# A change to a kernel

A Trainium2 kernel in Tile. Each change is traced through the code before it is run; then its result is given, and at the end why.

## The inputs

The reference program's inputs, by name, type and shape:

~~~text
x: float32 [4, 256, 256]
ctx_512: float32 [4, 64, 64]
g_xattn: float32 [4]
g_ffn: float32 [4]
L0_xattn_Wq: float32 [2048, 256]
L0_xattn_w_kc_q: float32 [16, 128, 192]
L0_xattn_w_kc_kv: float32 [16, 128, 64]
L0_xattn_W_qr: float32 [16, 192, 64]
L0_xattn_W_kr: float32 [16, 64, 64]
L0_xattn_Wo: float32 [256, 2048]
L0_ffn_gate_w: float32 [16, 256]
L0_ffn_gate_b: float32 [16]
L0_ffn_w1: float32 [16, 176, 256]
L0_ffn_b1: float32 [16, 176]
L0_ffn_w2: float32 [16, 256, 176]
L0_ffn_b2: float32 [16, 256]
L0_ffn_w3: float32 [16, 176, 256]
L0_ffn_b3: float32 [16, 176]
L0_ffn_ws1: float32 [352, 256]
L0_ffn_bs1: float32 [352]
L0_ffn_ws2: float32 [256, 352]
L0_ffn_bs2: float32 [256]
L0_ffn_ws3: float32 [352, 256]
L0_ffn_bs3: float32 [352]
L1_xattn_Wq: float32 [2048, 256]
L1_xattn_w_kc_q: float32 [16, 128, 192]
L1_xattn_w_kc_kv: float32 [16, 128, 64]
L1_xattn_W_qr: float32 [16, 192, 64]
L1_xattn_W_kr: float32 [16, 64, 64]
L1_xattn_Wo: float32 [256, 2048]
L1_ffn_w1: float32 [1024, 256]
L1_ffn_b1: float32 [1024]
L1_ffn_w2: float32 [256, 1024]
L1_ffn_b2: float32 [256]
L2_xattn_Wq: float32 [256, 256]
L2_xattn_Wkv_expand: float32 [512, 64]
L2_xattn_Wout: float32 [256, 256]
L2_ffn_weight: float32 [256, 256]
L2_ffn_bias: float32 [256]
L3_xattn_Wq: float32 [256, 256]
L3_xattn_Wkv_expand: float32 [512, 64]
L3_xattn_Wout: float32 [256, 256]
L3_ffn_gate_w: float32 [256, 8]
L3_ffn_w_gate_up: float32 [8, 256, 1024]
L3_ffn_w_down: float32 [8, 512, 256]
L3_ffn_shared_gate_up: float32 [256, 1024]
L3_ffn_shared_down: float32 [512, 256]
~~~

## The kernel

This version passes the check below. Parts that the changes do not touch are left out, as marked.

~~~python
from contextlib import ExitStack
import numpy as np
import concourse.bass as bass
import concourse.tile as tile
from concourse import mybir
from concourse.masks import make_identity
from concourse._compat import with_exitstack
F32 = mybir.dt.float32
BF16 = mybir.dt.bfloat16
F16 = mybir.dt.float16
I32 = mybir.dt.int32
U32 = mybir.dt.uint32
AF = mybir.ActivationFunctionType
ALU = mybir.AluOpType
AX = mybir.AxisListType
P = 128
B, S, D = 4, 256, 256
T = B * S
NT = T // P
TH = 512
NG = T // TH
TPG = TH // P
L, DC = 64, 64
NH, DK, CQ, CQH, R = 16, 128, 192, 96, 64
NP = NH // 2
NQ = NH // 4
EPS = 1e-5
NEG = -1e30
LOWEST = -3e38
TAKEN = 3e38
ROUND = 12582912.0
E0, F0, FC0 = 16, 176, 88
X0 = E0 + 2
K0 = 6
E3, F3 = 8, 512
K3 = 2
def _blocks(experts, keep):
    return (T * keep + experts * (P - 1)) // P
NB0, NB3 = _blocks(E0, K0), _blocks(E3, K3)
SURE0, SURE3 = 55, 20
W0U = 4 * F0
W0, W3 = W0U + 2 * D, 4 * F3 + 4 * D
BIG = E3 * W3
X0W = E0 * W0
HALF = 16384
EARLY3 = 4
HIDDEN = EARLY3 * W3
C_SLOTS = 3
FIXED = 2 * DC + 8 + 2 * E0 + E0 + 8 + 2 * E3 + 4 + NB0 + 8 + 2 * NT + 1 + L + 2 + 1
FIXED16 = P + NB0 + P + E0 * E0
@with_exitstack
def tile_flamingo(ctx: ExitStack, tc: tile.TileContext, a: dict, out: bass.AP):
    nc = tc.nc
    const = ctx.enter_context(tc.tile_pool(name="const", bufs=1))
    sb = ctx.enter_context(tc.tile_pool(name="sb", bufs=2))
    dram = ctx.enter_context(tc.tile_pool(name="dram", bufs=1, space=bass.MemoryType.DRAM))
    psum = ctx.enter_context(tc.tile_pool(name="psum", bufs=2, space=bass.MemoryType.PSUM))
    def ps_mm():
        return psum.tile([P, 512], F32, tag="mm", name="mm", bufs=4)
    def ps_wide():
        return psum.tile([P, 2, 512], F32, tag="wide", name="wide", bufs=2)
    def t4(shape, name, dtype=F32):
        return sb.tile(shape, dtype, tag="t4", name=name, bufs=6)
    def region(tag, cols, name):
        return sb.tile([P, cols], F32, tag=tag, name=name, bufs=1)
    class Carver:
        def __init__(self, *regions):
            self.left = list(regions)
        def __call__(self, shape, dtype=F32):
            n = int(np.prod(shape[1:]))
            words = n if dtype in (F32, I32) else (n + 1) // 2
            i = next(i for i, r in enumerate(self.left) if r.shape[1] >= words)
            cut = self.left[i][: shape[0], :words]
            self.left[i] = self.left[i][:, words:]
# ... lines 75 to 81 left out
    def small(shape, name, bufs=3):
        return sb.tile(shape, F32, tag=name, name=name, bufs=bufs)
    kept: dict = {}
    copies = [0]
    def evacuate(dst, src):
        copies[0] += 1
        if copies[0] % 2:
            nc.scalar.copy(dst, src)
        else:
            nc.vector.tensor_copy(dst, src)
    stream = const.tile([P, NT, D], F32, tag="x", name="x")
    x = [stream[:, t, :] for t in range(NT)]
    big = const.tile([P, BIG], F32, tag="big", name="big")
    def load_x(t, engine):
        engine.dma_start(out=x[t], in_=a["x"][t * P : (t + 1) * P, :])
    for t in range(TPG):
        load_x(t, nc.scalar if t % 2 else nc.sync)
    ident = const.tile([P, P], F32, tag="ident", name="ident")
    make_identity(nc, ident)
    ones = const.tile([P, P], F32, tag="ones", name="ones")
    nc.gpsimd.memset(ones, 1.0)
    eps = const.tile([P, 1], F32, tag="eps", name="eps")
    nc.gpsimd.memset(eps, EPS)
    def output_bias(name, src):
        c = const.tile([P, D], F32, tag="b2", name=name)
        nc.gpsimd.dma_start(out=c[: src.shape[0]], in_=src)
        return c
    fixed = const.tile([P, FIXED], F32, tag="fixed", name="fixed")
    fixed16 = const.tile([P, FIXED16], F16, tag="fixed16", name="fixed16")
    left, left16 = [fixed], [fixed16]
    def take(n, pieces=left):
        cut, pieces[0] = pieces[0][:, :n], pieces[0][:, n:]
        return cut
# ... lines 115 to 121 left out
    block = take(NB0)
    full = take(8)
# ... lines 124 to 128 left out
    place = take(P, left16)
    block16 = take(NB0, left16)
    before = take(P, left16)
    upto = take(E0 * E0, left16).rearrange("p (e f) -> p e f", e=E0)
    ones16 = const.tile([P, P], F16, tag="ones16", name="ones16")
    causal16 = const.tile([P, L], BF16, tag="causal16", name="causal16")
    ident16 = const.tile([P, P], BF16, tag="ident16", name="ident16")
    bias_0 = const.tile([96, 2 * F0], BF16, tag="bias_0", name="bias_0")
    shared_is = const.tile([96, 2], BF16, tag="shared_is", name="shared_is")
    bd_k = const.tile([P, B, P], F32, tag="bd_k", name="bd_k")
    ctxT = const.tile([DC, B, 2, L], F32, tag="ctxT", name="ctxT")
    tg = const.tile([P, 8], F32, tag="tg", name="tg")
    def whole(src, parts=P):
        def load(w):
            nc.sync.dma_start(out=w[:parts, : src.shape[1]], in_=src)
        return load
    def halves(src, n):
        def load(w):
            nc.sync.dma_start(
                out=w[:, : n * src.shape[1]].rearrange("p (c f) -> p c f", c=n),
                in_=src.rearrange("(c p) f -> p c f", p=P),
            )
        return load
    def head_attention(layer, quant):
        def load(w):
            nc.sync.dma_start(out=w[:, :1024], in_=a[f"L{layer}_q_out"])
            nc.sync.dma_start(out=w[:DC, 1024:1536], in_=a[f"L{layer}_kv"])
            if quant:
                nc.sync.dma_start(
                    out=w[:, 1536:2048].rearrange("p (c d) -> p c d", c=2),
                    in_=a["L2_weight"].rearrange("(c p) d -> p c d", p=P),
                )
        return load
# ... lines 162 to 171 left out
    at = [0, 0]
    def issue(upto=C_SLOTS):
        while at[0] < len(loads) and at[0] - at[1] < upto:
            name, load = loads[at[0]]
            w = sb.tile([P, 2048], F32, tag="C", name=f"w_{name}", bufs=C_SLOTS)
            load(w)
            loaded[name] = w
            at[0] += 1
    def used(name):
        del loaded[name]
        at[1] += 1
        issue()
    def load_experts0(lo, hi):
        w = big[:, lo * W0 : hi * W0].rearrange("p (e n) -> p e n", n=W0)
        for name, parts, at, n in (("w13", P, 0, W0U), ("w2", FC0, W0U, 2 * D)):
            nc.sync.dma_start(
                out=w[:parts, :, at : at + n],
                in_=a[f"L0_{name}"][:, lo * n : hi * n].rearrange("p (e n) -> p e n", n=n),
            )
    def load_experts3(lo, hi, after=None):
        for e in range(lo, hi):
            w = big[:, e * W3 : (e + 1) * W3]
            for name, at, n in (("w_gate_up", 0, 2), ("w_down", 4 * F3, 4)):
                src = a[f"L3_{name}"][e]
                ld = nc.sync.dma_start(
                    out=w[:, at : at + n * src.shape[1]].rearrange("p (c f) -> p c f", c=n),
                    in_=src.rearrange("(c p) f -> p c f", p=P),
                )
                if after is not None:
                    tc.add_manual_dep(
                        ld.ins,
                        after.ins.name,
                        mybir.DependencyInfo(mybir.DependencyClass.Sync, mybir.DependencyReason.DATA),
                        reason="not beside the sums' loads",
                    )
# ... lines 207 to 222 left out
    context = sb.tile([P, 512], F32, tag="low", name="context", bufs=1)
    ctx2, kvr = (context[:, i * B * DC : (i + 1) * B * DC].rearrange("p (b d) -> p b d", b=B) for i in range(2))
    nc.sync.dma_start(out=ctx2.rearrange("p b d -> p (b d)"), in_=a["ctx"])
    b2_0 = const.tile([P, D], F32, tag="b2", name="b2_0")[:X0]
    nc.sync.dma_start(out=b2_0, in_=a["L0_b2"])
    def prepare():
        work = t4([P, 1024], "work")
# ... lines 230 to 244 left out
        ps = ps_mm()
# ... lines 246 to 249 left out
        ps = ps_mm()
# ... lines 251 to 254 left out
        bias_t = sb.tile([P, 512], F32, tag="low", name="bias_t", bufs=1)[:96, : 2 * F0]
# ... lines 256 to 264 left out
        for rows in (slice(32, 64), slice(64, 96), slice(64, 96)):
# ... lines 266 to 272 left out
        for sums in (*sums0, *sums3):
            zeroed(sums[T:], zeros)
        yield
    sums0 = [dram.tile([T + P, D], F32, tag=f"sums0{i}", name=f"sums0{i}") for i in range(2)]
    sums3 = [dram.tile([T + P, D], F32, tag="sums3", name="sums3")]
    def zeroed(rows, zeros):
        nc.sync.dma_start(out=rows.rearrange("(p r) d -> p (r d)", p=P), in_=zeros[:, : rows.shape[0] * D // P])
    def tiled(rows, layer):
        order = "(p t) d -> p t d" if layer == 0 else "(t p) d -> p t d"
        return rows[:T].rearrange(order, t=NT)
    def keep_rows(sums, layer):
        for t in range(NT):
            nc.sync.dma_start(out=tiled(sums, layer)[:, t, :], in_=x[t])
    def layernorm(g):
        mv = small([P, TPG, 2], "mv")
        for i in range(TPG):
            st = small([P, 6], "st")
            nc.vector.bn_stats(st, x[g * TPG + i])
            nc.vector.bn_aggr(mv[:, i, :], st)
        rstd = small([P, TPG], "rstd")
        nc.scalar.activation(rstd, mv[:, :, 1], AF.Sqrt, bias=eps)
        nc.vector.reciprocal(rstd, rstd)
        xn = []
        for i in range(TPG):
            n = sb.tile([P, D], F32, tag="xn", name="xn", bufs=6)
            nc.vector.tensor_scalar(
                n, x[g * TPG + i], mv[:, i, 0:1], rstd[:, i : i + 1], ALU.subtract, ALU.mult
            )
            xn.append(n)
        return xn
    def transposed(tiles, dtype=F32):
        xT = sb.tile([P, 2, TH], dtype, tag="xT", name="xT", bufs=2)
        for c in range(2):
            ps = ps_mm()
            for i, n in enumerate(tiles):
                nc.tensor.transpose(ps[:, i * P : (i + 1) * P], n[:, c * P : (c + 1) * P], ident)
            evacuate(xT[:, c, :], ps)
        return xT
    def normalised():
        out = []
        for g in range(NG):
            xn = layernorm(g)
            out.append((transposed(xn), xn))
        return out
    def mm2(ps, w, xT):
        for c in range(2):
            nc.tensor.matmul(ps, w(c), xT[:, c, :], start=(c == 0), stop=(c == 1))
    def exponentials(e, src):
        groups, n = e.shape[1], e.shape[2]
        mx = sb.tile([P, 16], F32, tag="mx", name="mx", bufs=3)[:, :groups]
        nc.vector.tensor_reduce(mx, src, AX.X, ALU.max)
        nc.vector.tensor_tensor(e, src, mx.unsqueeze(2).to_broadcast([P, groups, n]), ALU.subtract)
        nc.scalar.activation(e, e, AF.Exp)
    def weights(e):
        groups, n = e.shape[1], e.shape[2]
        sm = sb.tile([P, 16], F32, tag="sm", name="sm", bufs=3)[:, :groups]
        nc.vector.tensor_reduce(sm, e, AX.X, ALU.add)
        nc.vector.reciprocal(sm, sm)
        nc.gpsimd.tensor_tensor(e, e, sm.unsqueeze(2).to_broadcast([P, groups, n]), ALU.mult)
    def softmax_inplace(e, src):
        exponentials(e, src)
        weights(e)
    def transposed_pairs(e):
        aT = t4([P, NP, P], "attnT")
        ev = e.rearrange("p h l -> p (h l)")
        for half in range(2):
            ps = ps_mm()
            for i in range(4):
                pr = half * 4 + i
                nc.tensor.transpose(ps[:, i * P : (i + 1) * P], ev[:, pr * P : (pr + 1) * P], ident)
            nc.scalar.copy(aT[:, half * 4 : half * 4 + 4, :].rearrange("p i t -> p (i t)"), ps)
        return aT
    def gated_add(t, ps, gate):
        nc.vector.scalar_tensor_tensor(x[t], ps, gate, x[t], ALU.mult, ALU.add)
    def in_flight(scores, attend, gate):
        made, outs = {}, {}
        for i in range(NT + 3):
            if i < NT:
                made[i] = scores(i)
            if i >= 3:
                gated_add(i - 3, outs.pop(i - 3)[:, :D], gate)
            if 1 <= i <= NT:
                weights(made[i - 1])
            if 2 <= i < NT + 2:
                outs[i - 2] = attend(i - 2, made.pop(i - 2))
    def in_turn(n, first, second):
        pending = None
        for i in range(n):
            made = first(i)
            if pending is not None:
                second(i - 1, pending)
            pending = made
        second(n - 1, pending)
# ... lines 366 to 440 left out
    def fold_output(w_kv, parts):
        wvo = sb.tile([P, NP, D], F32, tag="wvo", name="wvo", bufs=1)
# ... lines 443 to 464 left out
    def at_once(steps):
        while True:
            try:
                next(steps)
            except StopIteration as end:
                return end.value
    def streamed(name, cols, n):
        return [
            lambda i=i: (loaded[f"{name}{i}"][:, :cols], n, lambda: used(f"{name}{i}")) for i in range(2)
        ]
    def latents():
        t = big[:, HALF:].rearrange("p (g r t) -> p g r t", g=NG, r=NP)
        return [t[:, g] for g in range(NG)]
    def latent_attend(qcT, wvo, gate, swapped=False):
        vos: dict = {}
        def values(b):
            v = region(("wqk", "weff")[b % 2], 2048, "vo").rearrange("p (q j o) -> p q j o", q=4, j=2)
            for r in range(2):
                pss = [ps_mm() for _ in range(2)]
                for a_ in range(2):
                    for j, ps in enumerate(pss):
                        rows = slice(j * DC, (j + 1) * DC)
                        nc.tensor.matmul(
                            ps[a_ * L : (a_ + 1) * L, :],
                            bd_k[rows, b, j * L : (j + 1) * L],
                            wvo[rows, 4 * r + a_ : 4 * r + a_ + 3 : 2, :],
                            start=True,
                            stop=True,
                        )
                for j, ps in enumerate(pss):
                    evacuate(v[:, 2 * r : 2 * r + 2, (1 - j) if swapped and b >= B // 2 else j, :], ps.rearrange("p (q o) -> p q o", q=2))
            vos[b] = v.rearrange("p q j o -> p (q j) o")
        def scores(t):
            g, i = divmod(t, TPG)
            if t % 2 == 0:
                values(t // 2)
            ps = ps_wide()
            for pr in range(NP):
                q, a_ = divmod(pr, 2)
                nc.tensor.matmul(
                    ps[:, q // 2, q % 2 * 256 : (q % 2 + 1) * 256].rearrange("p (j a l) -> p j a l", j=2, a=2)[:, :, a_, :],
                    qcT[g][:, pr, i * P : (i + 1) * P],
                    bd_k[:, t // 2, :],
                    start=True,
                    stop=True,
                )
            e = t4([P, NH, L], "attn")
            exponentials(e, ps.rearrange("p a (h l) -> p (a h) l", l=L))
            return e
        def attend(t, e):
            aT, vo = transposed_pairs(e), vos[t // 2]
            ps = ps_mm()
            for s in range(NP):
                nc.tensor.matmul(ps[:, :D], aT[:, s, :], vo[:, s, :], start=(s == 0), stop=(s == NP - 1))
            return ps
        in_flight(scores, attend, gate)
    def attention0(gate):
# ... lines 522 to 524 left out
        ring = region("weff", 2048, "rotated").rearrange("p (i s t) -> p i s t", i=2, s=2)
# ... lines 526 to 586 left out
        def finished(f, g):
            for up, ps in enumerate(sums.pop((f, g))):
                last.append(nc.scalar.copy(qcT[g][:, 2 * f + up, :], ps))
# ... lines 590 to 614 left out
        tc.add_manual_dep(
# ... lines 616 to 625 left out
    def fold1():
        w_qr = loaded["L1_qr"][:CQH].rearrange("q (s h r) -> q s h r", s=2, h=NH)
        inner = t4([P, NP, DK], "inner")
        for h8 in range(2):
            w_kcT = loaded[f"L1_qk{h8}"][:CQH].rearrange("q (h s k) -> q h s k", h=NP, s=2)
            ps = ps_mm()
            for i in range(4):
                for s in range(2):
                    for j in range(2):
                        nc.tensor.matmul(
                            ps[j * R : (j + 1) * R, i * DK : (i + 1) * DK],
                            w_qr[:, s, h8 * NP + 2 * i + j, :],
                            w_kcT[:, 2 * i + j, s, :],
                            start=(s == 0),
                            stop=(s == 1),
                        )
            evacuate(inner[:, h8 * 4 : h8 * 4 + 4, :].rearrange("r i k -> r (i k)"), ps)
            used(f"L1_qk{h8}")
            yield
        used("L1_qr")
        w_kr = loaded["L1_kv"][:, NH * DC : NH * DC + NP * DC].rearrange("r (i d) -> r i d", i=NP)
        folded = t4([DK, NP, 2, DC], "folded")
        pss = [ps_mm() for _ in range(2)]
        for i in range(NP):
            for j, ps in enumerate(pss):
                rows = slice(j * R, (j + 1) * R)
                nc.tensor.matmul(
                    ps[:, i * DC : (i + 1) * DC], inner[rows, i, :], w_kr[rows, i, :], start=True, stop=True
                )
        for j, ps in enumerate(pss):
            evacuate(folded[:, :, j, :], ps.rearrange("k (i d) -> k i d", i=NP))
        folded = folded.rearrange("k i j d -> k (i j) d")
        yield
        weff = region("weff", 2048, "weff").rearrange("p (c n) -> p c n", c=2)
        for h8 in range(2):
            w_q = loaded[f"L1_wq{h8}"].rearrange("k (h d) -> k h d", h=NP)
            for c in range(2):
                ps = ps_mm()
                for i in range(NP):
                    nc.tensor.matmul(
                        ps[:, i * DC : (i + 1) * DC],
                        w_q[:, i, c * P : (c + 1) * P],
                        folded[:, h8 * NP + i, :],
                        start=True,
                        stop=True,
                    )
                evacuate(weff[:, c, h8 * 512 : (h8 + 1) * 512], ps)
                if c:
                    used(f"L1_wq{h8}")
                yield
        wvo = yield from fold_output(loaded["L1_kv"][:, : NH * DC], streamed("L1_wo", 2048, NP))
        used("L1_kv")
        return weff, wvo
    def attention1(gate):
        weff, wvo = kept.pop("fold1")
        qcT = latents()
        xT = [transposed(layernorm(0))]
        for g in range(NG):
            for pr in range(NP):
                if g == 0 and pr == NP // 2:
                    xT.append(transposed(layernorm(1)))
                ps = ps_mm()
                mm2(ps, lambda c: weff[:, c, pr * P : (pr + 1) * P], xT[g])
                evacuate(qcT[g][:, pr, :], ps)
        latent_attend(qcT, wvo, gate)
    def keys_values(layer, kbd, vbd):
        w_kv = loaded[f"L{layer}"][:DC, 1024:1536]
        nc.gpsimd.memset(vbd, 0.0)
        kbd = kbd.rearrange("p (h b i l) -> p h b i l", h=2, b=B, i=4)
        vbd = vbd.rearrange("p (b r j d) -> p b r j d", b=B, r=NP, j=2)
        for half in range(2):
            ps = ps_mm()
            kT = ps[:, : B * L].rearrange("p (b l) -> p b l", b=B)
            nc.tensor.matmul(kT, w_kv[:, half * P : (half + 1) * P], ctxT[:, :, 0, :], start=True, stop=True)
            for b in range(B):
                nc.vector.tensor_tensor(
                    kbd[:, half, b],
                    kT[:, b : b + 1, :].to_broadcast([P, 4, L]),
                    which.unsqueeze(2).to_broadcast([P, 4, L]),
                    ALU.mult,
                )
        for b in range(B):
            ps = ps_mm()
            nc.tensor.matmul(
                ps[:, :D], ctxT[:, b].rearrange("d j l -> d (j l)"), w_kv[:, D : 2 * D], start=True, stop=True
            )
            psv = ps[:, :D].rearrange("p (r j d) -> p r j d", r=NP, j=2)
            for j in range(2):
                rows = slice(j * L, (j + 1) * L)
                evacuate(vbd[rows, b, :, j, :], psv[rows, :, j, :])
        return kbd, vbd
    def attention23(layer, gate, kbd, vbd):
# ... lines 718 to 720 left out
        products, qT = [], []
        for g in range(NG):
            xT = transposed(layernorm(g))
            pss = [ps_mm() for _ in range(2)]
# ... lines 725 to 727 left out
        for pss in products:
            q = sb.tile([P, 2, TH], F32, tag="xT", name="qT", bufs=2)
# ... lines 730 to 771 left out
        def attend(t, e):
# ... lines 773 to 784 left out
            cT = sb.tile([P, 2 * P], F32, tag="xn", name="ctxTok", bufs=6)
# ... lines 786 to 795 left out
    def keyed(layer, gate):
        if layer == 2:
            values = region("wqk", 2048, "values")
            kept[2] = keys_values(2, region("weff", 2048, "kbd2"), values[:, :1024])
            kept["values"] = values[:, 1024:]
        attention23(layer, gate, *kept.pop(layer))
        if layer == 2:
            kept[3] = keys_values(3, region("wvo", 2048, "kbd3"), kept.pop("values"))
    def chosen(xT, w, n, keep, bias, gate, extra, cut):
# ... lines 805 to 835 left out
        cw = sb.tile([P, NT, X0], F32, tag="cw", name="cw", bufs=1)[:, :, : n + extra]
# ... lines 837 to 849 left out
        return cw, gated, mask
    def placed(mask, n, keep, nb, stride, number, cut, keeping):
        order = [cut([P, NT, 8 + n]) for _ in range(2)]
        for o in order:
# ... lines 854 to 858 left out
        ps = ps_mm()
        pos_ps = ps[:, : (NT + 1) * n].rearrange("p (t e) -> p t e", e=n)
        nc.tensor.matmul(pos_ps, before, m16, start=True, stop=False)
        for j in range(1, NT + 1):
            nc.tensor.matmul(pos_ps[:, j:, :], ones16, m16[:, : NT + 1 - j, :], start=False, stop=(j == NT))
        step, at = 1, 0
# ... lines 865 to 907 left out
        hit = [cut([P, NT, P], F16) for _ in range(2)]
        val = [cut([P, NT, nb], F16) for _ in range(2)]
        ps = ps_mm()
        src = ps[:, :nb]
        for k in range(keep):
# ... lines 913 to 927 left out
            yield
        none = cut([P, nb])
        scatter = keeping([P, nb], I32)
        gather = keeping([P, nb], I32)
        nc.vector.tensor_scalar(none, src, 0.0, spare, ALU.is_equal, ALU.mult)
        nc.vector.scalar_tensor_tensor(scatter, src, -1.0, none, ALU.add, ALU.add)
        nc.vector.tensor_scalar(gather, scatter, T - 1, None, ALU.bitwise_and)
        passed = own.rearrange("p k m -> p (k m)").bitcast(F16)[:, : nb * n].rearrange("p (b e) -> p b e", e=n)
        expert = keeping([P, nb])
        offset = keeping([1, nb], I32)
        used_blocks = keeping([1, 1], I32)
        nc.vector.tensor_copy(used_blocks, ends[0:1, n - 1 : n])
        nc.vector.tensor_tensor(
            passed,
            block[:, :nb].unsqueeze(2).to_broadcast([P, nb, n]),
            ends.unsqueeze(1).to_broadcast([P, nb, n]),
            ALU.is_ge,
        )
        nc.vector.tensor_reduce(expert, passed, AX.X, ALU.add)
        nc.vector.tensor_scalar(expert, expert, n - 1.0, None, ALU.min)
        nc.vector.tensor_scalar(offset, expert[0:1], float(stride), None, ALU.mult)
        return gather, scatter, expert, offset, used_blocks
    def stored(normal, layer, n):
        xd = dram.tile([T, D + n], F32, tag=f"xd{layer}", name=f"xd{layer}")
        for g, xn in enumerate(normal):
            for i, n in enumerate(xn):
                t = g * TPG + i
                nc.sync.dma_start(out=tiled(xd, layer)[:, t, :D], in_=n)
        return xd
    def with_weights(xd, layer, gated):
        nc.sync.dma_start(out=tiled(xd, layer)[:, :, D:], in_=gated)
    class Experts:
        def __init__(self, route, xd, n, nb, stride, width, chunk, sums, w, bias, hTs, between):
            self.gather, self.scatter, self.expert, self.offset, self.used = route
            self.xd, self.experts, self.nb, self.stride = xd, n, nb, stride
            self.width, self.chunk, self.n = width, chunk, width // chunk
            self.sums, self.w, self.bias, self.hTs = sums, w, bias, hTs
            self.between = between
            self.ring = [sb.tile([P, 4, D], F32, tag="xT", name="ring", bufs=2) for _ in range(2)]
            self.weight: dict = {}
            self.xs: dict = {}
            self.at: dict = {}
            self.st: dict = {}
        def fetch(self, b):
            xs = sb.tile([P, D + self.experts], F32, tag="xn", name="xs", bufs=6)
            nc.gpsimd.indirect_dma_start(
                out=xs,
                out_offset=None,
                in_=self.xd,
                in_offset=bass.IndirectOffsetOnAxis(ap=self.gather[:, b : b + 1].bitcast(U32), axis=0),
            )
            self.xs[b] = xs
        def turn(self, b):
            st = t4([P, 1024], "blk")
            ps = ps_mm()
            for c in range(2):
                nc.tensor.transpose(ps[:, c * P : (c + 1) * P], self.xs[b][:, c * P : (c + 1) * P], ident)
            nc.vector.tensor_copy(st[:, :D], ps[:, :D])
            n = self.experts
            own = small([P, E0], "own")
            w = self.weight[b] = small([P, 1], "weight", 4)
            nc.vector.scalar_tensor_tensor(
                own[:, :n],
                block[:, :n],
                self.expert[:, b : b + 1],
                self.xs.pop(b)[:, D:],
                ALU.is_equal,
                ALU.mult,
                accum_out=w,
            )
            self.st[b] = st
            self.at[b] = nc.tensor.value_load(
                self.offset[0:1, b : b + 1], min_val=0, max_val=self.stride * (self.w.shape[1] // self.stride - 1)
            )
        def up(self, b):
# ... lines 1003 to 1005 left out
            if self.bias is not None:
# ... lines 1007 to 1017 left out
                gate, lin = ps[:, 0, :n], ps[:, 0, n : 2 * n]
            else:
                for c in range(2):
                    for k in range(2):
# ... lines 1022 to 1029 left out
            nc.scalar.activation(s, gate, AF.Silu)
            nc.vector.scalar_tensor_tensor(s, lin, self.weight.pop(b), s, ALU.mult, ALU.mult)
        def turn_hidden(self, b):
            st, f = self.st[b], self.chunk
            ps = ps_mm()
            for j in range(self.n):
                nc.tensor.transpose(ps[:f, j * P : (j + 1) * P], st[:, D + j * f : D + (j + 1) * f], ident)
            hT = self.hTs(st, b)
            nc.scalar.copy(hT, ps[:f, : self.n * P])
            self.st[b] = st, hT
        def down(self, b):
            (st, hT), r = self.st.pop(b), self.at.pop(b) + 4 * self.width
            ps = ps_mm()
            for j in range(self.n):
                nc.tensor.matmul(
                    ps[:, :D],
                    hT[:, j * P : (j + 1) * P],
                    self.w[: self.chunk, bass.ds(r + j * D, D)],
                    start=(j == 0),
                    stop=(j == self.n - 1),
                )
            y = self.ring[b // 4 % 2][:, b % 4, :]
            if b % 2:
                nc.vector.tensor_copy(y, ps[:, :D])
            else:
                nc.scalar.copy(y, ps[:, :D])
            nc.gpsimd.indirect_dma_start(
                out=self.sums[b % len(self.sums)],
                out_offset=bass.IndirectOffsetOnAxis(ap=self.scatter[:, b : b + 1].bitcast(U32), axis=0),
                in_=y,
                in_offset=None,
                compute_op=ALU.add,
            )
        def run(self, sure):
            self.blocks(0, sure, self.between)
            used = nc.values_load(self.used, min_val=0, max_val=self.nb)
            with tc.If(used > sure):
                self.blocks(sure, self.nb, lambda i: None)
        def blocks(self, first, last, between):
            for b in range(first, min(first + 4, last)):
                self.fetch(b)
            for i in range(first, last + 2):
                if i + 4 < last:
                    self.fetch(i + 4)
                if i < last:
                    self.turn(i)
                if i >= first + 2:
                    self.turn_hidden(i - 2)
                if first < i <= last:
                    self.up(i - 1)
                if i >= first + 2:
                    self.down(i - 2)
                between(i)
    def in_three(n, first, second, third):
        for i in range(n + 2):
            for k, f in enumerate((first, second, third)):
                if 0 <= i - k < n:
                    f(i - k)
    def ffn0(gate):
        normal = normalised()
        xT = [xt for xt, _ in normal]
        xd = stored([xn for _, xn in normal], 0, E0)
        work, places = big[:, X0W : BIG - 400], Carver(big[:, BIG - 400 :])
        cut = Carver(work)
        route: list = []
        def routing():
            cw, gated, mask = yield from chosen(xT, gate0, E0, K0, gate0_b, gate, 2, cut)
            route.append(cw)
            with_weights(xd, 0, gated)
            route.append((yield from placed(mask, E0, K0, NB0, W0, number0, cut, places)))
        steps = routing()
        next(steps)
# ... lines 1102 to 1104 left out
        def up(t):
# ... lines 1106 to 1111 left out
            for c in range(2):
                for j in range(2):
                    nc.tensor.matmul(
                        ps[:, j, : 2 * F0], xT[g][:, c, i * P : (i + 1) * P], s13[:, j, c, :], start=False, stop=(c == 1)
                    )
            st = t4([P, 1024], "shared")
            s = st[:, : 2 * F0].rearrange("p (j f) -> p j f", j=2)
            nc.scalar.activation(s, ps[:, :, :F0], AF.Silu)
            nc.vector.tensor_tensor(s, ps[:, :, F0 : 2 * F0], s, ALU.mult)
            held[t] = st
            next(steps, None)
        def turn(t):
            ps = ps_mm()
            for j in range(4):
                nc.tensor.transpose(ps[:FC0, j * P : (j + 1) * P], held[t][:, j * FC0 : (j + 1) * FC0], ident)
            nc.scalar.copy(held[t][:FC0, 512:], ps[:FC0])
            next(steps, None)
        def down(t):
            hT = held.pop(t)[:FC0, 512:]
            ps = ps_mm()
            for j in range(4):
# ... lines 1133 to 1135 left out
            pt = ps_mm()
            nc.tensor.transpose(pt[:X0, :P], route[0][:, t, :], ident)
            cwT = sb.tile([P, D], F32, tag="xn", name="cwT", bufs=6)[:X0, :P]
            nc.scalar.copy(cwT, pt[:X0, :P])
            nc.tensor.matmul(ps[:, :D], cwT, b2_0, start=False, stop=True)
            gated_add(t, ps[:, :D], gate)
        in_three(NT, up, turn, down)
        for _ in steps:
            pass
        used("L0_s13")
        used("L0_s2")
        keep_rows(sums0[0], 0)
        placing = route[1]
        expert = placing[2]
        choice = places([96, NB0], BF16)
        nc.vector.tensor_scalar(choice, expert[:96], expert_of, None, ALU.is_equal)
        def hTs(st, b):
            return st[:FC0, 432:688]
        fold = fold1()
        ended = []
        ternary = ternary1()
        def between(i):
            if i % 3 == 2 and not ended:
                try:
                    next(fold)
                except StopIteration as end:
                    ended.append(end.value)
            if i > 32 and ended:
                next(ternary, None)
        moe = Experts(placing, xd, E0, NB0, W0, F0, FC0, sums0, big[:, : E0 * W0], (bias_0, choice), hTs, between)
        moe.run(SURE0)
        kept["fold1"] = ended[0]
        for t in range(NT):
            if t % TPG == 0:
                tiles = slice(t, t + TPG)
                nc.sync.dma_start(out=stream[:, tiles, :], in_=tiled(sums0[0], 0)[:, tiles, :])
                more = t4([P, TPG, D], "more")
                nc.scalar.dma_start(out=more, in_=tiled(sums0[1], 0)[:, tiles, :])
            if t % 2 == 0:
                two, its = slice(t, t + 2), slice(t % TPG, t % TPG + 2)
                done = nc.vector.tensor_tensor(stream[:, two, :], stream[:, two, :], more[:, its, :], ALU.add)
        load_experts3(0, EARLY3, done)
        for _ in ternary:
            pass
    def ffn3(gate):
        normal = normalised()
        xT = [xt for xt, _ in normal]
        xd = stored([xn for _, xn in normal], 3, E3)
        cut = Carver(*(region(tag, 2048, "scratch3") for tag in ("weff", "wqk")))
        route: list = []
        def routing():
            _, gated, mask = yield from chosen(xT, gate3, E3, K3, None, gate, 0, cut)
            with_weights(xd, 3, gated)
            route.append((yield from placed(mask, E3, K3, NB3, W3, number3, cut, cut)))
        steps = routing()
        next(steps)
        gu = loaded["L3_sgu"].rearrange("p (c k n) -> p c k n", c=2, k=2)
        dn = loaded["L3_sd"][:, :1024].rearrange("p (f o) -> p f o", f=4)
        held: dict = {}
        def up(t):
            g, i = divmod(t, TPG)
            ps = ps_wide()
            for c in range(2):
                for k in range(2):
                    nc.tensor.matmul(
                        ps[:, k, :], xT[g][:, c, i * P : (i + 1) * P], gu[:, c, k, :], start=(c == 0), stop=(c == 1)
                    )
            st = t4([P, 1024], "shared")
            s = st[:, :F3]
            nc.scalar.activation(s, ps[:, 0, :], AF.Silu)
            nc.vector.tensor_tensor(s, ps[:, 1, :], s, ALU.mult)
            held[t] = st
            next(steps, None)
        def turn(t):
            ps = ps_mm()
            for j in range(4):
                nc.tensor.transpose(ps[:, j * P : (j + 1) * P], held[t][:, j * P : (j + 1) * P], ident)
            nc.scalar.copy(held[t][:, 512:], ps)
            next(steps, None)
        def down(t):
            hT = held.pop(t)[:, 512:]
            ps = ps_mm()
            for j in range(4):
                nc.tensor.matmul(ps[:, :D], hT[:, j * P : (j + 1) * P], dn[:, j, :], start=(j == 0), stop=(j == 3))
            gated_add(t, ps[:, :D], gate)
        in_three(NT, up, turn, down)
        for _ in steps:
            pass
        used("L3_sgu")
        used("L3_sd")
        keep_rows(sums3[0], 3)
        hidden = region("wvo", 2048, "hidden3")
        def hTs(st, b):
            return hidden[:, (b % 4) * 512 : (b % 4 + 1) * 512]
        moe = Experts(route[0], xd, E3, NB3, W3, F3, P, sums3, big, None, hTs, lambda i: None)
        moe.run(SURE3)
    def ternary(k):
        return loaded[f"L1_w{k}"][:, :1024].bitcast(BF16)
    def three_terms(terms, v, rest):
        nc.scalar.copy(terms[0], v)
        nc.gpsimd.tensor_tensor(rest, v, terms[0], ALU.subtract)
        nc.vector.tensor_copy(terms[1], rest)
        nc.vector.tensor_tensor(terms[2], rest, terms[1], ALU.subtract)
    def ternary1():
        n = D * 1024
        sums = small([P, 2], "sums", 1)
        for k in range(2):
            part = small([P, 16], "part", 2)
            for i in range(4):
                nc.vector.tensor_reduce(
                    part[:, i * 4 : (i + 1) * 4],
                    loaded[f"L1_w{k + 1}"][:, i * 512 : (i + 1) * 512].rearrange("p (a b) -> p a b", a=4),
                    AX.X,
                    ALU.add,
                    apply_absolute_value=True,
                )
                yield
            nc.vector.tensor_reduce(sums[:, k : k + 1], part, AX.X, ALU.add)
        ps = ps_mm()
        nc.tensor.matmul(ps[:, :2], ones, sums, start=True, stop=True)
        thr = small([P, 2], "thr", 1)
        nthr = small([P, 2], "nthr", 1)
        nc.vector.tensor_scalar(thr, ps[:, :2], 1.0 / n, 0.7, ALU.mult, ALU.mult)
        nc.vector.tensor_scalar(nthr, thr, -1.0, None, ALU.mult)
        for k in range(2):
            for i in range(4):
                v = loaded[f"L1_w{k + 1}"][:, i * 512 : (i + 1) * 512]
                low = sb.tile([P, 512], F32, tag="low", name="low", bufs=1)
                nc.vector.tensor_scalar(low, v, nthr[:, k : k + 1], None, ALU.is_le)
                nc.vector.scalar_tensor_tensor(
                    ternary(k + 1)[:, i * 512 : (i + 1) * 512], v, thr[:, k : k + 1], low, ALU.is_ge, ALU.subtract
                )
                yield
    def ffn1(gate):
# ... lines 1270 to 1273 left out
        def inputs(g):
            two = sb.tile([P, 2, 2, TH], BF16, tag="xT", name="xT", bufs=2)
# ... lines 1276 to 1309 left out
        def down(g, terms):
            for i in range(TPG):
# ... lines 1312 to 1321 left out
                y = sb.tile([P, D], F32, tag="xn", name="y", bufs=6)
# ... lines 1323 to 1328 left out
    def quantised(q, v, inv):
        nc.vector.tensor_scalar(q, v, inv, ROUND, ALU.mult, ALU.add)
        nc.vector.tensor_scalar(q, q, ROUND, 127.0, ALU.subtract, ALU.min)
        nc.vector.tensor_scalar(q, q, -128.0, None, ALU.max)
    def ffn2(gate):
# ... lines 1334 to 1347 left out
        ps = ps_mm()
# ... lines 1349 to 1355 left out
        ps = ps_mm()
        nc.tensor.matmul(ps[:, :D], ones, diag.rearrange("p c o -> p (c o)"), start=True, stop=True)
        evacuate(wsb, ps[:, :D])
        for g in range(NG):
            xn = layernorm(g)
            xs = small([P, TPG], "xs")
            xi = small([P, TPG], "xi")
            for i, n in enumerate(xn):
                nc.vector.tensor_reduce(xs[:, i : i + 1], n, AX.X, ALU.max, apply_absolute_value=True)
            nc.vector.tensor_scalar(xs, xs, 1.0 / 127.0, 1e-12, ALU.mult, ALU.max)
            nc.vector.reciprocal(xi, xs)
            for i, n in enumerate(xn):
                quantised(n, n, xi[:, i : i + 1])
            xqT = transposed(xn, BF16)
            for i in range(TPG):
# ... lines 1371 to 1375 left out
                y = sb.tile([P, D], F32, tag="xn", name="y", bufs=6)
                nc.vector.scalar_tensor_tensor(y, ps[:, :D], xs[:, i : i + 1], wsb, ALU.mult, ALU.mult)
                nc.vector.tensor_tensor(y, y, bias_2, ALU.add)
                gated_add(g * TPG + i, y, gate)
    steps = [
        attention0,
        ffn0,
        attention1,
        ffn1,
        lambda gate: keyed(2, gate),
        ffn2,
        lambda gate: keyed(3, gate),
        ffn3,
    ]
    for i, step in enumerate(steps):
        k = 4 * (i % 2) + i // 2
        step(tg[:, k : k + 1])
    for i in range(4):
        rows = slice(i * T // 4, (i + 1) * T // 4)
        to, of = (v[rows].rearrange("(p r) d -> p (r d)", r=4) for v in (out, sums3[0]))
        engine = nc.scalar if i % 2 else nc.sync
        engine.dma_start(out=to, in_=of)
def _rope(length, dim):
    f32 = np.float32
    inv = f32(1.0) / np.power(f32(10000.0), np.arange(0, dim, 2, dtype=f32) / f32(dim))
    f = np.arange(length, dtype=f32)[:, None] * inv[None, :].astype(f32)
    return np.repeat(np.sin(f), 2, axis=-1), np.repeat(np.cos(f), 2, axis=-1)
def _halves(w):
    return w.reshape(2, P, -1).transpose(1, 0, 2).reshape(P, -1)
def _layout(i):
    a = {
        "x": i["x"].reshape(T, D),
        "ctx": np.tile(i["ctx_512"].transpose(1, 0, 2).reshape(L, -1), (2, 1)),
# ... lines 1409 to 1412 left out
    a["ropeq"] = np.stack([np.tile(ropeq[:64], (2, 1, 1, 1)), np.tile(ropeq[64:], (4, 1, 1, 1))], axis=1)
# ... lines 1414 to 1416 left out
    ropek = np.tile(np.stack([cos, sin], axis=1), (2, 1, 1))
# ... lines 1418 to 1453 left out
    a["L0_b13"] = np.tile(np.pad(np.concatenate([b1, b3], axis=1), ((0, 32 - X0), (0, 0))), (3, 1))
# ... lines 1455 to 1469 left out
def _fixed(i, ropek):
    row = np.arange(P)[:, None]
# ... lines 1472 to 1494 left out
    def beside(parts, dtype):
        parts = [p.reshape(P, -1) if p.ndim > 1 else np.tile(p, (P, 1)) for p in parts]
        return np.concatenate(parts, axis=1).astype(dtype)
    return beside(wide, np.float32), beside(narrow, np.float16)
def kernel(**inputs):
# ... lines 1500 to 1504 left out
    aps = {
        k[3:]: nc.dram_tensor(k, v.shape, mybir.dt.from_np(v.dtype), kind="ExternalInput").ap()
        for k, v in arrays.items()
    }
    out = nc.dram_tensor("out_dram", (T, D), F32, kind="ExternalOutput").ap()
# ... lines 1510 to 1514 left out
~~~

## The check

Each version is built for the chip and then run in the instruction-level simulator with its race detector on. The run must end, and the outputs must be finite and agree with the reference within bounds. A version can fail by a data race, a semaphore race, a deadlock, NaN or inf, wrong values, a read of memory that it has not written, or a refusal by the build. The simulator fills memory that was never written with NaN and refuses most reads of bytes that still belong to an earlier tile. Tile gives a tile its slot at its first write; tiles of one tag take their slots in the order in which the code first writes them, while other ready work may be reordered; a deadlock over slots is found when the kernel is built. The race detector takes semaphore waits and drains, with what follows from them, as order. Queue order serves between TensorE's matmuls and transposes, except in the row-tile case below; on another engine it does not order a compute instruction's write after an earlier compute instruction's read, whatever the distance. It also counts as data races, when nothing orders them, two engines on one PSUM bank and 32-partition quadrant, reads included; two matmuls from different row tiles of one tiling mode into one bank and quadrant; and two Pool instructions in which different Q7 cores both read or both write the same 16 partitions, the cores being counted from each operand's start partition. A wait on an engine's compute instruction covers its earlier compute instructions. Most reads of SBUF or PSUM bytes last written under another tensor's name are refused, padding included.

## Change 1, to the kernel above

~~~diff
--- before.py
+++ after.py
@@ -38,6 +38,7 @@
     return (T * keep + experts * (P - 1)) // P
 NB0, NB3 = _blocks(E0, K0), _blocks(E3, K3)
 SURE0, SURE3 = 55, 20
+HOT0, HOT3 = 3, 1
 W0U = 4 * F0
 W0, W3 = W0U + 2 * D, 4 * F3 + 4 * D
 BIG = E3 * W3
@@ -678,6 +679,7 @@
         return weff, wvo
     def attention1(gate):
         weff, wvo = kept.pop("fold1")
+        ternary = ternary1()
         qcT = latents()
         xT = [transposed(layernorm(0))]
         for g in range(NG):
@@ -687,6 +689,9 @@
                 ps = ps_mm()
                 mm2(ps, lambda c: weff[:, c, pr * P : (pr + 1) * P], xT[g])
                 evacuate(qcT[g][:, pr, :], ps)
+                next(ternary, None)
+        for _ in ternary:
+            pass
         latent_attend(qcT, wvo, gate)
     def keys_values(layer, kbd, vbd):
         w_kv = loaded[f"L{layer}"][:DC, 1024:1536]
@@ -957,12 +962,14 @@
     def with_weights(xd, layer, gated):
         nc.sync.dma_start(out=tiled(xd, layer)[:, :, D:], in_=gated)
     class Experts:
-        def __init__(self, route, xd, n, nb, stride, width, chunk, sums, w, bias, hTs, between):
+        def __init__(self, route, xd, n, nb, stride, width, chunk, sums, w, bias, hTs, between, rows, hot, room):
             self.gather, self.scatter, self.expert, self.offset, self.used = route
             self.xd, self.experts, self.nb, self.stride = xd, n, nb, stride
             self.width, self.chunk, self.n = width, chunk, width // chunk
             self.sums, self.w, self.bias, self.hTs = sums, w, bias, hTs
             self.between = between
+            self.rows, self.hot, self.room = rows, hot, room
+            self.hits: dict = {}
             self.ring = [sb.tile([P, 4, D], F32, tag="xT", name="ring", bufs=2) for _ in range(2)]
             self.weight: dict = {}
             self.xs: dict = {}
@@ -1048,11 +1055,16 @@
                     start=(j == 0),
                     stop=(j == self.n - 1),
                 )
-            y = self.ring[b // 4 % 2][:, b % 4, :]
+            y = t4([P, 1024], "extra")[:, :D] if b >= self.sure else self.ring[b // 4 % 2][:, b % 4, :]
             if b % 2:
                 nc.vector.tensor_copy(y, ps[:, :D])
             else:
                 nc.scalar.copy(y, ps[:, :D])
+            if b >= self.sure - self.hot:
+                self.hits[b] = self.hit(b), y
+                if b >= self.sure:
+                    self.add([self.hits.pop(b)])
+                return
             nc.gpsimd.indirect_dma_start(
                 out=self.sums[b % len(self.sums)],
                 out_offset=bass.IndirectOffsetOnAxis(ap=self.scatter[:, b : b + 1].bitcast(U32), axis=0),
@@ -1060,11 +1072,38 @@
                 in_offset=None,
                 compute_op=ALU.add,
             )
-        def run(self, sure):
+        def hit(self, b):
+            base, step = self.rows
+            row, at = small([P, 1], "row"), small([P, NT], "at")
+            nc.vector.tensor_copy(row, self.scatter[:, b : b + 1])
+            nc.vector.tensor_scalar(at, base, row, -1.0 / step, ALU.subtract, ALU.mult)
+            h = self.room(b)
+            nc.vector.tensor_tensor(
+                h,
+                place.unsqueeze(1).to_broadcast([P, NT, P]),
+                at.unsqueeze(2).to_broadcast([P, NT, P]),
+                ALU.is_equal,
+            )
+            return h
+        def add(self, hits, done=lambda t: None):
+            for t in range(0, NT, 2):
+                ps = ps_mm()
+                for u in range(2):
+                    for i, (h, y) in enumerate(hits):
+                        nc.tensor.matmul(
+                            ps[:, u * D : (u + 1) * D], h[:, t + u, :], y, start=(i == 0), stop=(i == len(hits) - 1)
+                        )
+                two = stream[:, t : t + 2, :]
+                nc.vector.tensor_tensor(two, ps.rearrange("p (u d) -> p u d", u=2), two, ALU.add)
+                done(t)
+        def run(self, sure, collect, done=lambda t: None):
+            self.sure = sure
             self.blocks(0, sure, self.between)
+            collect()
             used = nc.values_load(self.used, min_val=0, max_val=self.nb)
             with tc.If(used > sure):
                 self.blocks(sure, self.nb, lambda i: None)
+            self.add(list(self.hits.values()), done)
         def blocks(self, first, last, between):
             for b in range(first, min(first + 4, last)):
                 self.fetch(b)
@@ -1142,8 +1181,6 @@
         in_three(NT, up, turn, down)
         for _ in steps:
             pass
-        used("L0_s13")
-        used("L0_s2")
         keep_rows(sums0[0], 0)
         placing = route[1]
         expert = placing[2]
@@ -1153,30 +1190,39 @@
             return st[:FC0, 432:688]
         fold = fold1()
         ended = []
-        ternary = ternary1()
         def between(i):
-            if i % 3 == 2 and not ended:
+            if i == 3:
+                used("L0_s13")
+                used("L0_s2")
+            if i > 4 and i % 4 == 1 and not ended:
                 try:
                     next(fold)
                 except StopIteration as end:
                     ended.append(end.value)
-            if i > 32 and ended:
-                next(ternary, None)
-        moe = Experts(placing, xd, E0, NB0, W0, F0, FC0, sums0, big[:, : E0 * W0], (bias_0, choice), hTs, between)
-        moe.run(SURE0)
+        added = []
+        def collect():
+            more = [t4([P, TPG, D], "more") for _ in range(NG)]
+            groups = [slice(g * TPG, (g + 1) * TPG) for g in range(NG)]
+            for g in range(NG):
+                nc.sync.dma_start(out=stream[:, groups[g], :], in_=tiled(sums0[0], 0)[:, groups[g], :])
+            for g in range(NG):
+                nc.sync.dma_start(out=more[g], in_=tiled(sums0[1], 0)[:, groups[g], :])
+            for t in range(0, NT, 2):
+                two, its = slice(t, t + 2), slice(t % TPG, t % TPG + 2)
+                added.append(
+                    nc.vector.tensor_tensor(stream[:, two, :], stream[:, two, :], more[t // TPG][:, its, :], ALU.add)
+                )
+        def room(b):
+            if b >= SURE0:
+                return t4([P, NT, P], "hit")
+            return work[:, (b - SURE0 + HOT0) * 1024 :][:, :1024].rearrange("p (t q) -> p t q", t=NT)
+        rows = block[:, :NT], float(NT)
+        moe = Experts(
+            placing, xd, E0, NB0, W0, F0, FC0, sums0, big[:, : E0 * W0], (bias_0, choice), hTs, between, rows, HOT0, room
+        )
+        moe.run(SURE0, collect)
         kept["fold1"] = ended[0]
-        for t in range(NT):
-            if t % TPG == 0:
-                tiles = slice(t, t + TPG)
-                nc.sync.dma_start(out=stream[:, tiles, :], in_=tiled(sums0[0], 0)[:, tiles, :])
-                more = t4([P, TPG, D], "more")
-                nc.scalar.dma_start(out=more, in_=tiled(sums0[1], 0)[:, tiles, :])
-            if t % 2 == 0:
-                two, its = slice(t, t + 2), slice(t % TPG, t % TPG + 2)
-                done = nc.vector.tensor_tensor(stream[:, two, :], stream[:, two, :], more[:, its, :], ALU.add)
-        load_experts3(0, EARLY3, done)
-        for _ in ternary:
-            pass
+        load_experts3(0, EARLY3, added[-1])
     def ffn3(gate):
         normal = normalised()
         xT = [xt for xt, _ in normal]
@@ -1227,8 +1273,37 @@
         hidden = region("wvo", 2048, "hidden3")
         def hTs(st, b):
             return hidden[:, (b % 4) * 512 : (b % 4 + 1) * 512]
-        moe = Experts(route[0], xd, E3, NB3, W3, F3, P, sums3, big, None, hTs, lambda i: None)
-        moe.run(SURE3)
+        def collect():
+            for t in range(NT):
+                engine = nc.scalar if t % 2 else nc.sync
+                engine.dma_start(out=x[t], in_=tiled(sums3[0], 3)[:, t, :])
+        def done(t):
+            engine = nc.scalar if t % 4 else nc.sync
+            rows = slice(t * P, (t + 2) * P)
+            engine.dma_start(out=out[rows].rearrange("(t p) d -> p t d", p=P), in_=stream[:, t : t + 2, :])
+        hits = sb.tile([P, 2048], F32, tag="C", name="hits", bufs=C_SLOTS)
+        def room(b):
+            if b >= SURE3:
+                return t4([P, NT, P], "hit")
+            return hits[:, (b - SURE3 + HOT3) * 1024 :][:, :1024].rearrange("p (t q) -> p t q", t=NT)
+        moe = Experts(
+            route[0],
+            xd,
+            E3,
+            NB3,
+            W3,
+            F3,
+            P,
+            sums3,
+            big,
+            None,
+            hTs,
+            lambda i: None,
+            (full, 1.0),
+            HOT3,
+            room,
+        )
+        moe.run(SURE3, collect, done)
     def ternary(k):
         return loaded[f"L1_w{k}"][:, :1024].bitcast(BF16)
     def three_terms(terms, v, rest):
@@ -1390,11 +1465,6 @@
     for i, step in enumerate(steps):
         k = 4 * (i % 2) + i // 2
         step(tg[:, k : k + 1])
-    for i in range(4):
-        rows = slice(i * T // 4, (i + 1) * T // 4)
-        to, of = (v[rows].rearrange("(p r) d -> p (r d)", r=4) for v in (out, sums3[0]))
-        engine = nc.scalar if i % 2 else nc.sync
-        engine.dma_start(out=to, in_=of)
 def _rope(length, dim):
     f32 = np.float32
     inv = f32(1.0) / np.power(f32(10000.0), np.arange(0, dim, 2, dtype=f32) / f32(dim))
~~~

### Trace

1. Hunks in order.
- `HOT0, HOT3 = 3, 1`: constants.
- `attention1`: `ternary1()` is stepped in the projection loop and drained. It touches tags `part`, `sums`, `thr`, `nthr`, `low`, one `mm` bank and the two C slots of `L1_w1` and `L1_w2`.
- `Experts.__init__`: `rows`, `hot`, `room`, `hits`.
- `down`: `y` comes from `t4` for b >= sure; blocks from sure-hot on return before the scatter.
- `hit`, `add`, `run`: tags `row` and `at`, one-hot tiles, `mm` banks, `stream`.
- `ffn0`: both `used` calls move to i == 3, the fold steps at i = 5, 9, ..., and `collect`, `room` and `rows` are new.
- `ffn3`: `collect`, `done`, and a C tile `hits`; the final `out` copies are removed.

2. Which blocks go where in layer 0? NB0 = (6144 + 2032)//128 = 63, sure = 55. Blocks 0..51 scatter into `sums0[b % 2]`. Blocks 52, 53 and 54 are kept in `self.hits`. Blocks 55..62, inside the If, add at once and pop. After the If, `self.hits.values()` holds exactly three entries, so every block lands once. In layer 3 NB3 = (2048 + 1016)//128 = 23: blocks 0..18 scatter, 19 is held, and 20..22 add inside the If.

3. Does a held `y` survive? For 52..54, `b // 4 % 2` = 1 and the slices are 0, 1, 2 of `ring[1]`. Block 51 uses `ring[0]`. Later blocks take `t4(..., "extra")`, not the ring, so nothing overwrites it. Layer 3's b = 19 sits in `ring[0]` slice 3, likewise untouched. No other `xT` tile is requested before the closing `add`.

4. Is the one-hot room inside `work` and idle? X0W = 16*1216 = 19456, BIG = 24576, so `work` has 24576-400-19456 = 4720 columns. Blocks 52..54 take 0..1023, 1024..2047 and 2048..3071. The expert weights end at 19456 and `places` starts at 24176, so neither overlaps. Old routing scratch there is finished, since `for _ in steps` precedes, and what must live on was cut from `places`. `load_experts3(0, 4)` writes columns below 12288. `latents()` starts at 16384 and does overlap, but it is written in attention1, after the matmuls that read the hits; it is the same tile `big`, so that write is tracked.

5. Is the index arithmetic right? `at = (base - row) * (-1/step) = (row - base)/step`. Layer 0 is laid out "(p t)", row = 8p + t, base = `block[:, :8]`. `block` is compared with expert numbers in `turn`, so it counts 0, 1, 2, .... Row 19 gives at[3] = 2 and at[2] = 2.125, so only t = 3 and q = 2 match. The division by 8 is exact. The first trip and the last (row 1023, t = 7, at = 127) agree.
Layer 3 is "(t p)", step 1, base = `full`, which must be 128t. `full`, `place` and `spare` are filled in omitted lines (`_fixed`), so their contents are not visible and are not guessed at. Eight columns match NT, and `place` is a [P, P] fp16 table, in which 0..127 would be exact.

6. What of empty slots? src = 0 gives scatter = spare - 1, and `gather = scatter & (T-1)` keeps the fetch in range, so xs is finite. The padding rows `sums[T:]` imply scatter >= T. In layer 0 an integral `at` is then >= 128, and in layer 3 1024 - 896 = 128 with full = 128t; neither matches. The zero column times a finite `y` gives no NaN.

7. Are the PSUM groups sound? Per pair t in layer 0's closing `add`: u = 0 has three matmuls with start on the first and stop on the last, then u = 1 on columns 256..511. The second start clears the bank's written bits, not its data (the Trainium skill, "PSUM — Partial Sum Buffer"). The group of u = 0 is already closed, so its sum stands. u = 1 adds only to its own columns. K = 128 and M = 128 throughout, so no row tiles arise. Vector reads one PSUM input and one SBUF input, which is legal.
`lhsT = h[:, t + u, :]` is [slot, token] and `y` is [slot, d], so the product is [token, d], matching `stream[:, t + u, :]`. Both are fp32.

8. Are the `hit` operands legal? `tensor_copy` from int32 [P,1] to fp32 stays below 2^24. `tensor_scalar` has an fp32 pointer scalar and an immediate. The compare is fp16 against fp32 into fp32 SBUF, all from partition 0. These are legal on VectorE.

9. Can the t4 slots deadlock in the If? At the first write of blk i+2, live tiles are blk i and blk i+1, with extra and hit of i-1 already read by `add` in program order. Then down(i) writes extra_i and hit_i: at most five live among six. The older ones return to the free pool. `collect` takes two `more` tiles when all block tiles are finished, and their readers precede the If. During the folds, inner, folded and three blk tiles make five, as the steps are ordered.

10. Does `collect` read complete data? It loads `tiled(sums0[0])` and `sums0[1]`, DRAM tiles that the traced scatters wrote; Tile adds waits for those. The Trainium skill's DMA page ("DMA: Bandwidth & Descriptors") says that completion semaphores, not queues, order such accesses, and Tile derives them here. The If no longer scatters, so nothing is added to sums after the reading. `added[-1]` exists before `load_experts3`.

11. Does the fold finish? Calls fall at i = 5, 9, ..., 53, thirteen in all (the loop ends at i = 56). Printed yields are 2 + 1 + 4 = 7; `fold_output`'s yields are partly left out. Up to five more fit; with more, `ended[0]` would fail. Its product is four 512-column banks, so about four is plausible, though not seen. The loads of `L1_kv` and `L1_qk0`, which it needs, follow `used` at i = 3, two trips before i = 5.

12. Does `ternary1` have its inputs? The fold ends with `used("L1_kv")`, by which time the C queue has reached `L1_w1` and `L1_w2`, the order the old `ternary1` relied on too. There are 8 + 8 yields against 2*8 calls of `next`; the drain loop finishes the tail before ffn1 reads `ternary(k)`. `low` has one buffer, written and read within each trip.

13. Output: `done(t)` for t = 0, 2, 4, 6 writes rows t*128..(t+2)*128, covering 1024 rows, after the vector add on the same slice. The `hits` C tile comes after both `used` calls of layer 3; its read columns 0..1023 are written in full by `hit(19)`. `collect` reloads x[0..7] from `sums3[0]` after `keep_rows` and the scatters, which are tracked.

14. Space: new tags are `row` (3 x 32 B padded) and `at` (3 x 32 B), 192 B. Omitted tiles prevent a full total.

15. Weighing: no printed line leads to a failure. What stays open are the contents of `full` and the yields in `fold_output`. The riskiest new access is the held `y` in the ring across the If; `y = t4([P, 1024], "extra")[:, :D] if b >= self.sure` closes it. The forecast is a pass.

Verdict before the run: it passes the check (chance of passing: 83 in 100).

### Result

The version passed the check.

## Why change 1 passed

A near version deadlocked:

~~~text
DeadlockException: Deadlock detected!
Tile blk_8157 (needed by I-8144, BassTileConditionalBlock from kernel.py::1104) is waiting for a slot of tag 't4' of pool 'sb' (bufs=6); only 1 of that tag's slots is held (by hit_8120), but this control-flow block can't start until as many are free as its body uses.
If the tiles on a line above must be live at the same time, raise bufs= for their tag or give some of them another tag.
  line 1575, in kernel: with tile.TileContext(nc) as tc:
~~~

From that version to this one:

~~~diff
--- before.py
+++ after.py
@@ -1282,4 +1282,9 @@
             rows = slice(t * P, (t + 2) * P)
             engine.dma_start(out=out[rows].rearrange("(t p) d -> p t d", p=P), in_=stream[:, t : t + 2, :])
+        hits = sb.tile([P, 2048], F32, tag="C", name="hits", bufs=C_SLOTS)
+        def room(b):
+            if b >= SURE3:
+                return t4([P, NT, P], "hit")
+            return hits[:, (b - SURE3 + HOT3) * 1024 :][:, :1024].rearrange("p (t q) -> p t q", t=NT)
         moe = Experts(
             route[0],
@@ -1297,5 +1302,5 @@
             (full, 1.0),
             HOT3,
-            lambda b: t4([P, NT, P], "hit"),
+            room,
         )
         moe.run(SURE3, collect, done)
~~~

The easiest place to break is the one-hot tile of layer 3's held block across the If. Block 19 is not added before `with tc.If(used > sure):`. `self.hits[b] = self.hit(b), y` keeps its tile until `self.add(list(self.hits.values()), done)`, which stands after the If.

In the near version that tile came from `lambda b: t4([P, NT, P], "hit")`. The message reports one slot of `t4` held, by `hit_8120`, and an If that cannot start until as many slots are free as its body uses. The body writes blocks 20 to 22, each with a `blk`, an `extra` and a `hit`: at least nine `t4` tiles over six slots. So it likely asks for all six. Five were free, and the sixth is released only after the If, which closes the cycle.

Here `hits` is a tile of tag `C`, and `room(19)` returns its columns 0 to 1023. Only `if b >= SURE3:` takes `t4`, inside the If. Both `used` calls of layer 3 precede that tile. The held `y` is in the ring, and layer 0's three held one-hots lie in `work`, so no `t4` tile is live across either If. The deciding rule, that the block needs its body's slots free at entry, comes from the message.

On a chip. No chip run of this version is shown, and a pass in the simulator leaves that open.

The trace in hindsight. The forecast was right, but the reasons only partly reach the risk. Step 13 places the one-hot in the C tile without saying that this frees `t4` at the If. Step 9 counts "at most five live among six"; that holds inside the body, yet it is not the test. By that count one tile held outside would make six and fit, while the near version deadlocked with exactly one held. Step 15 is false in "The riskiest new access is the held `y`": the near version broke on the held `hit`. Steps 5 and 6 leaned on left-out tables, and step 11 guessed that `fold_output` yields "about four". The pass settles that the tables serve this test and that `fold_output` yields at most five, since seven printed yields and thirteen calls leave room for five.

To carry over. When a change keeps a pool tile that the body does not use live across a `tc.If`, compare the slots free at entry with all the tiles of that tag that the body first writes (at most `bufs`), not with the body's peak of live tiles.
